# A change to a kernel

A Trainium2 kernel in Tile. Each change is traced through the code before it is run; then its result is given, and at the end why.

## The inputs

The reference program's inputs, by name, type and shape:

~~~text
x: float32 [16, 256, 256]
ctx_1024: float32 [16, 256, 256]
L0_attn_ln_w: float32 [256]
L0_attn_ln_b: float32 [256]
L0_attn_w_q: float32 [256, 256]
L0_attn_w_kv: float32 [256, 512]
L0_attn_w_o: float32 [256, 256]
L0_attn_theta: float32 []
L0_xattn_mlp_weight: float32 [1, 512]
L0_xattn_mlp_bias: float32 [1]
L0_ffn_gate_w: float32 [16, 256]
L0_ffn_w_gate: float32 [16, 256, 128]
L0_ffn_w_up: float32 [16, 256, 128]
L0_ffn_w_down: float32 [16, 128, 256]
L0_ffn_ws_gate: float32 [256, 128]
L0_ffn_ws_up: float32 [256, 128]
L0_ffn_ws_down: float32 [128, 256]
~~~

## The kernel

This version passes the check below. Parts that the changes do not touch are left out, as marked.

~~~python
import math
from contextlib import ExitStack
import numpy as np
import concourse.bass as bass
import concourse.tile as tile
from concourse import mybir
from concourse._compat import with_exitstack
from concourse.bass import ds, ts
from concourse.masks import make_identity
F32 = mybir.dt.float32
I32 = mybir.dt.int32
AF = mybir.ActivationFunctionType
ALU = mybir.AluOpType
AX = mybir.AxisListType
PSUM = bass.MemoryType.PSUM
P = 128
EPS = 1e-5
ROW = 264
HEADS, HD = 16, 16
TOP_SCALE = 2.5
FREQS_BASE = (
    0.0, 0.10897155106067657, 0.2773171067237854, 0.537386953830719,
    0.9391579627990723, 1.5598368644714355, 2.518697738647461, 4.000000953674316,
)
ROUND = 1.5 * 2.0**23
def two_pi_pieces():
    rest, pieces = 2 * math.pi, []
    for bits in (9, 21, 33):
        piece = math.floor(rest * 2.0**bits) / 2.0**bits
        pieces.append(piece)
        rest -= piece
    return pieces + [rest]
# ... lines 33 to 54 left out
):
    nc = tc.nc
    B, T, D = x.shape
    E, _, M = w_gate.shape
    KT = D // P
    TT = T // P
    NT = B * TT
    H2 = 2 * HEADS
    GRP = HEADS // 4
    VW = 32
    HALF = HD // 2
    const = ctx.enter_context(tc.tile_pool(name="const", bufs=1))
    xin = ctx.enter_context(tc.tile_pool(name="xin", bufs=2))
    x_all = const.tile([P, NT, D], F32, name="x_all")
    loaded = {}
    def load(b):
        nc.sync.dma_start(out=x_all[:, ts(b, TT)], in_=x[b].rearrange("(t p) d -> p t d", p=P))
        ct = xin.tile([P, TT, D], F32, tag="c", name=f"c_{b}")
        nc.sync.dma_start(out=ct, in_=ctx_1024[b].rearrange("(t p) d -> p t d", p=P))
        loaded[b] = ct
    load(0)
    theta_bc = const.tile([P, 1], F32, name="theta_bc")
    nc.sync.dma_start(out=theta_bc, in_=theta.partition_broadcast(P))
    lnw_sb = const.tile([P, KT], F32, name="lnw_sb")
    lnb_sb = const.tile([P, KT], F32, name="lnb_sb")
    with nc.allow_non_contiguous_dma(reason="a feature to a partition, once"):
        nc.sync.dma_start(out=lnw_sb, in_=ln_w.rearrange("(k p) -> p k", p=P))
        nc.sync.dma_start(out=lnb_sb, in_=ln_b.rearrange("(k p) -> p k", p=P))
    wqkv = const.tile([P, KT, 3 * D], F32, name="wqkv")
    nc.sync.dma_start(out=wqkv[:, :, 0:D], in_=w_q.rearrange("(k p) f -> p k f", p=P))
    nc.sync.dma_start(out=wqkv[:, :, D : 3 * D], in_=w_kv.rearrange("(k p) f -> p k f", p=P))
    mlp_bc = const.tile([P, 2 * D], F32, name="mlp_bc")
    nc.sync.dma_start(out=mlp_bc, in_=mlp_weight[0].partition_broadcast(P))
    bias_bc = const.tile([P, 1], F32, name="bias_bc")
    nc.sync.dma_start(out=bias_bc, in_=mlp_bias.partition_broadcast(P))
    wo_sb = const.tile([P, KT, D], F32, name="wo_sb")
    for k in range(KT):
        half = w_o[ts(k, P)].rearrange("(j two d) f -> two j d f", two=2, d=HD)
        for i in range(2):
            nc.sync.dma_start(out=wo_sb[ts(i, P // 2), k], in_=half[i])
    gate_sb = const.tile([E, D], F32, name="gate_sb")
    nc.sync.dma_start(out=gate_sb, in_=gate_w)
    wgu_sb = const.tile([P, E + 1, KT, 2, M], F32, name="wgu_sb")
    wd_sb = const.tile([M, E + 1, D], F32, name="wd_sb")
    def load_experts(part, parts):
        n = E // parts
        es = ds(part * n, n)
        for i, w in enumerate((w_gate, w_up)):
            for e in range(part * n, part * n + n):
                nc.sync.dma_start(
                    out=wgu_sb[:, e, :, i], in_=w[e].rearrange("(k p) m -> p k m", p=P)
                )
        nc.sync.dma_start(out=wd_sb[:, es], in_=w_down[es].rearrange("e m d -> m e d"))
        if part == 0:
            for i, w in enumerate((ws_gate, ws_up)):
                nc.sync.dma_start(
                    out=wgu_sb[:, E, :, i], in_=w.rearrange("(k p) m -> p k m", p=P)
                )
            nc.sync.dma_start(out=wd_sb[:, E], in_=ws_down)
    NB = (2 * NT * P + E * (P - 1)) // P
    listed = nc.dram_tensor("listed", [NB * P, ROW], F32, kind="Internal").ap()
    given = nc.dram_tensor("given", [2 * NT * P, D], F32, kind="Internal").ap()
    ident = const.tile([P, P], F32, name="ident")
    make_identity(nc, ident)
    ones = const.tile([P, T], F32, name="ones")
    nc.vector.memset(ones, 1.0)
    mask = const.tile([P, 2], F32, name="mask")
    for i in range(2):
        nc.vector.tensor_reduce(
            mask[:, i : i + 1], ident.rearrange("p (j two d) -> p two j d", two=2, d=HD)[:, i],
            AX.XY, ALU.add,
        )
    empty = const.tile([P, ROW], F32, name="empty")
    nc.gpsimd.memset(empty, 0.0)
    nc.gpsimd.memset(empty[:, D + 1 : D + 2].bitcast(I32), 2 * NT * P)
    def apart(ins, key):
        tc.declare_no_dep(ins.ins, group=key, reason="each choice of a token has a row of its own")
        tc.add_to_no_dep_group(key, ins.ins)
        return ins
    def behind(ins, others):
        for other in others:
            tc.add_manual_dep(
                ins.ins, other.ins.name,
                mybir.DependencyInfo(mybir.DependencyClass.Sync, mybir.DependencyReason.DATA),
                reason="reads what all of them wrote",
            )
    enlisted, gave = [], []
    def clear(part, parts):
        n0, n1 = NB * part // parts, NB * (part + 1) // parts
        nc.sync.dma_start(
            out=listed.rearrange("(n p) d -> p n d", p=P)[:, n0:n1],
            in_=empty.unsqueeze(1).to_broadcast([P, n1 - n0, ROW]),
        )
    dest = const.tile([P, NT, 2], I32, name="dest")
    nc.gpsimd.iota(dest, pattern=[[2 * P, NT], [1, 2]], base=0, channel_multiplier=2)
    def iota(name, shape, pattern, base, step):
        t = const.tile(shape, F32, name=name)
        nc.gpsimd.iota(
            t, pattern=pattern, base=base, channel_multiplier=step,
            allow_small_or_imprecise_dtypes=True,
        )
        return t
    rev = iota("rev", [P, E], [[-1, E]], E, 0)
    pcol = iota("pcol", [P, 1], [[0, 1]], 0, 1)
    tri = iota("tri", [P, P], [[1, P]], 0, 0)
    nc.vector.tensor_scalar(tri, tri, pcol, None, ALU.is_gt)
    count = const.tile([P, TT, E], F32, name="count")
    ends = const.tile([P, E], F32, name="ends")
    offs = const.tile([P, E], F32, name="offs")
    firsts = const.tile([P, E + 1], F32, name="firsts")
    for t in (count, ends, offs, firsts):
        nc.vector.memset(t, 0.0)
    owners = const.tile([P, B], F32, name="owners")
    steps = const.tile([P, E], F32, name="steps")
    nc.vector.memset(steps, 1.0)
    nc.vector.memset(steps[:, E - 1 : E], 1.0 - E)
    owner_row = const.tile([1, P], I32, name="owner_row")
    cosf = const.tile([P, TT, HALF, 2], F32, name="cosf")
    sinf = const.tile([P, TT, HALF, 2], F32, name="sinf")
    with tc.tile_pool(name="rope", bufs=1) as rp:
        def col(name):
            return rp.tile([P, 1], F32, name=name)
# ... lines 177 to 186 left out
        freqs = rp.tile([P, HALF], F32, name="freqs")
# ... lines 188 to 190 left out
        pos = rp.tile([P, TT], F32, name="pos")
# ... lines 192 to 195 left out
        def angles(name):
            return rp.tile([P, TT, HALF], F32, name=name)
# ... lines 198 to 220 left out
    h3T = const.tile([P, KT, NT * P], F32, name="h3T")
    gateT = const.tile([P, KT, E], F32, name="gateT")
    vaug_bufs = []
    for i in range(2):
        va = const.tile([P, TT, HEADS, VW], F32, name=f"vaug_{i}")
        nc.gpsimd.memset(va, 0.0)
        nc.gpsimd.memset(va[:, :, :, HD : HD + 1], 1.0)
        vaug_bufs.append(va)
    enc = const.tile([P, NT], F32, name="enc")
    neg_half = const.tile([P, TT], F32, name="neg_half")
    nc.vector.memset(neg_half, -0.5)
    with tc.tile_pool(name="work", bufs=2) as work, tc.tile_pool(
        name="small", bufs=4
    ) as small, tc.tile_pool(name="tiny", bufs=1) as tiny_p, tc.tile_pool(name="p_sc", bufs=2, space=PSUM) as p_sc, tc.tile_pool(
        name="p_av", bufs=2, space=PSUM
    ) as p_av, tc.tile_pool(name="p_t", bufs=2, space=PSUM) as p_t:
        def stats(src):
            mv = small.tile([P, TT, 2], F32, tag="mv", name="mv")
            for t in range(TT):
                st = small.tile([P, 6], F32, tag="st", name="st")
                nc.vector.bn_stats(st, src[:, t])
                nc.vector.bn_aggr(mv[:, t], st)
            return mv
        def rsqrt_eps(var):
            r = small.tile([P, TT], F32, tag="rs", name="rs")
            nc.gpsimd.tensor_scalar(r, var, 1.0, EPS, ALU.mult, ALU.add)
            nc.gpsimd.tensor_tensor(r, r, neg_half, ALU.pow)
            return r
        def normed(h, src, mv, r):
            neg = small.tile([P, TT], F32, tag="neg", name="neg")
            nc.gpsimd.tensor_scalar(neg, mv[:, :, 0], -1.0, 1.0, ALU.mult, ALU.mult)
            for t in range(TT):
                nc.gpsimd.tensor_scalar(
                    h[:, t, 0:D], src[:, t], neg[:, t : t + 1], r[:, t : t + 1], ALU.add, ALU.mult
                )
        class Sequence:
            def __init__(self, b):
                self.b = b
                self.x = x_all[:, ts(b, TT)]
            def norms(self, step):
                b = self.b
                if step == 0:
                    if b + 1 < B:
                        load(b + 1)
                    if b < 8:
                        load_experts(b, 8)
                    if 1 <= b < 4:
                        clear(b - 1, 3)
                    self.mv = stats(self.x)
                elif step == 1:
                    var = self.mv[:, :, 1]
                    r1 = rsqrt_eps(var)
                    v2 = small.tile([P, TT], F32, tag="v2", name="v2")
                    nc.gpsimd.tensor_tensor(v2, r1, r1, ALU.mult)
                    nc.gpsimd.tensor_tensor(v2, v2, var, ALU.mult)
                    r2 = rsqrt_eps(v2)
                    nc.gpsimd.tensor_tensor(r2, r2, r1, ALU.mult)
                    self.h = work.tile([P, TT, D], F32, tag="h", name="h")
                    normed(self.h, self.x, self.mv, r2)
                elif step == 2:
                    ct = loaded.pop(b)
                    for t in range(TT):
                        junk = work.tile([P, D], F32, tag="junk", name="junk_c")
                        nc.vector.scalar_tensor_tensor(
                            junk, ct[:, t], 1.0, mlp_bc[:, 0:D], ALU.mult, ALU.mult,
                            accum_out=enc[:, b * TT + t : b * TT + t + 1],
                        )
            def projections(self, step):
                if step == 0:
                    self.hT = work.tile([P, KT, T], F32, tag="hT", name="hT")
                    tp = p_t.tile([P, KT, T], F32, tag="t", name="tp_h")
                    for k in range(KT):
                        for t in range(TT):
                            nc.tensor.transpose(tp[:, k, ts(t, P)], self.h[:, t, ts(k, P)], ident)
                    for k in range(KT):
                        nc.scalar.activation(
                            self.hT[:, k], tp[:, k], AF.Identity,
                            bias=lnb_sb[:, k : k + 1], scale=lnw_sb[:, k : k + 1],
                        )
                    self.qkr = work.tile([P, TT, 2 * D], F32, tag="qkr", name="qkr", bufs=1)
                elif step in (1, 2):
                    self.project_qk(step - 1)
                elif step == 3:
                    self.va = va = vaug_bufs[self.b % 2]
                    pv = p_t.tile([P, TT, D], F32, tag="t", name="pv")
                    for t in range(TT):
                        for k in range(KT):
                            nc.tensor.matmul(
                                pv[:, t], lhsT=self.hT[:, k, ts(t, P)],
                                rhs=wqkv[:, k, 2 * D : 3 * D],
                                start=(k == 0), stop=(k == KT - 1),
                            )
                    for t in range(TT):
                        nc.scalar.copy(
                            va[:, t, :, 0:HD], pv[:, t].rearrange("p (h d) -> p h d", d=HD)
                        )
                elif step == 5:
                    self.qT = work.tile([P, KT, T], F32, tag="qT", name="qT")
                    nc.scalar.copy(self.qT, self.transposed(0))
                elif step == 6:
                    self.kT = kT = work.tile([P, 2, KT, T], F32, tag="kT", name="kT")
                    tp = self.transposed(D)
                    nc.scalar.activation(kT[:, 0], tp, AF.Copy, scale=mask[:, 0:1])
                    nc.vector.tensor_scalar(kT[:, 1], tp, mask[:, 1:2], None, ALU.mult)
            def project_qk(self, t):
                pq = p_t.tile([P, H2, HALF, 2], F32, tag="t", name="pq")
                pq_flat = pq.rearrange("p h i two -> p (h i two)")
                for k in range(KT):
                    nc.tensor.matmul(
                        pq_flat, lhsT=self.hT[:, k, ts(t, P)], rhs=wqkv[:, k, 0 : 2 * D],
                        start=(k == 0), stop=(k == KT - 1),
                    )
                rot = work.tile([P, H2, HD], F32, tag="rot", name="rot")
                m2 = work.tile([P, H2, HALF, 2], F32, tag="m2", name="m2")
                nc.vector.tensor_tensor(
                    rot, pq.rearrange("p h i two -> p h (i two)"),
                    cosf[:, t].rearrange("p i two -> p (i two)").unsqueeze(1)
                    .to_broadcast([P, H2, HD]),
                    ALU.mult,
                )
                nc.vector.tensor_tensor(
                    m2, pq[:, :, :, ::-1],
                    sinf[:, t].unsqueeze(1).to_broadcast([P, H2, HALF, 2]), ALU.mult,
                )
                nc.gpsimd.tensor_tensor(
                    self.qkr[:, t], rot.rearrange("p h d -> p (h d)"),
                    m2.rearrange("p h i two -> p (h i two)"), ALU.add,
                )
            def transposed(self, first):
                tp = p_t.tile([P, KT, T], F32, tag="t", name="tp_qk")
                for k in range(KT):
                    for t in range(TT):
                        nc.tensor.transpose(
                            tp[:, k, ts(t, P)], self.qkr[:, t, ds(first + k * P, P)], ident
                        )
                return tp
            def scores(self, g):
                scs = [p_sc.tile([P, 2, TT, T], F32, tag="sc", name=f"sc_{i}") for i in range(2)]
                for kt in range(TT):
                    for j in range(4):
                        rows = ts(j, 32)
                        nc.tensor.matmul(
                            scs[j // 2][:, j % 2, kt],
                            lhsT=self.kT[rows, g % 2, g // 2, ts(kt, P)],
                            rhs=self.qT[rows, g // 2],
                            start=True, stop=True,
                        )
                self.a = []
                for sc in scs:
                    a = work.tile([P, 2, TT, T], F32, tag="a", name="a", bufs=4)
                    nc.scalar.activation(a, sc, AF.Square, bias=1.0, scale=HD**-0.5)
                    self.a.append(a)
            def products(self, g, a):
                if g == 0:
                    self.xs = work.tile([P, GRP, T], F32, tag="xs", name="xs", bufs=1)
                if g % 2 == 0:
                    self.av = p_av.tile([P, 2, T], F32, tag="av", name="av")
                av = self.av
                for kt in range(TT):
                    for rhs in ("ones", "a"):
                        for j in range(4):
                            head = 8 * (g // 2) + 2 * j + g % 2
                            nc.tensor.matmul(
                                av[ts(j, 32), g % 2], lhsT=self.va[:, kt, head],
                                rhs=ones if rhs == "ones" else a[j // 2][:, j % 2, kt],
                                start=(kt == 0 and rhs == "ones"),
                                stop=(kt == TT - 1 and rhs == "a"),
                            )
                if g == 1:
                    nc.scalar.copy(self.xs[:, 0:2], av)
                elif g == 3:
                    nc.vector.tensor_copy(self.xs[:, 2:4], av)
            def rest(self, step):
                x1 = self.x
                if step in (2, 3):
                    self.normalise(step - 2)
                elif step == 5:
                    self.wvT = work.tile([P, KT, T], F32, tag="hT", name="wvT")
                    tp = p_t.tile([P, KT, T], F32, tag="t", name="tp_wv")
                    for k in range(KT):
                        for q in range(TT):
                            nc.tensor.transpose(
                                tp[:, k, ts(q, P)],
                                self.wv[:, q].rearrange("p h d -> p (h d)")[:, ts(k, P)], ident,
                            )
                    nc.scalar.copy(self.wvT, tp)
                elif step == 6:
                    py = p_t.tile([P, TT, D], F32, tag="t", name="py")
                    for q in range(TT):
                        for k in range(KT):
                            nc.tensor.matmul(
                                py[:, q], lhsT=self.wvT[:, k, ts(q, P)], rhs=wo_sb[:, k],
                                start=(k == 0), stop=(k == KT - 1),
                            )
                    nc.vector.tensor_tensor(x1, py, x1, ALU.add)
                    mv = stats(x1)
                    dec = small.tile([P, TT], F32, tag="dec", name="dec")
                    for t in range(TT):
                        junk = work.tile([P, D], F32, tag="junk", name="junk_d")
                        nc.vector.scalar_tensor_tensor(
                            junk, x1[:, t], mv[:, t, 0:1], mlp_bc[:, D : 2 * D],
                            ALU.subtract, ALU.mult, accum_out=dec[:, t : t + 1],
                        )
                    r = rsqrt_eps(mv[:, :, 1])
                    nc.gpsimd.tensor_tensor(dec, dec, r, ALU.mult)
                    nc.gpsimd.tensor_scalar(dec, dec, bias_bc, 0.0, ALU.add, ALU.add)
                    self.dec = dec
                elif step == 7:
                    pe = p_t.tile([P, T], F32, tag="t", name="pe")
                    for t in range(TT):
                        n = self.b * TT + t
                        nc.tensor.matmul(
                            pe[:, ts(t, P)], lhsT=enc[:, n : n + 1].to_broadcast([P, P]),
                            rhs=ident, start=True, stop=True,
                        )
                    for t in range(TT):
                        nc.vector.scalar_tensor_tensor(
                            x1[:, t], x1[:, t], self.dec[:, t : t + 1], pe, ALU.add, ALU.add
                        )
                    mv = stats(x1)
                    self.h3 = work.tile([P, TT, ROW], F32, tag="h3", name="h3", bufs=3)
                    normed(self.h3, x1, mv, rsqrt_eps(mv[:, :, 1]))
            def normalise(self, q):
                if q == 0:
                    self.wv = work.tile([P, TT, HEADS, HD], F32, tag="wv", name="wv", bufs=1)
                xt_ps = p_t.tile([P, HEADS, VW], F32, tag="t", name="xt_ps")
                for g in range(GRP):
                    nc.tensor.transpose(
                        xt_ps[:, ts(g, 4)].rearrange("p h d -> p (h d)"),
                        self.xs[:, g, ts(q, P)], ident,
                    )
                rec = small.tile([P, HEADS], F32, tag="rec", name="rec")
                nc.vector.reciprocal(rec, xt_ps[:, :, HD])
                nc.vector.tensor_tensor(
                    self.wv[:, q], xt_ps[:, :, 0:HD],
                    rec.unsqueeze(2).to_broadcast([P, HEADS, HD]), ALU.mult,
                )
            def route(self, step):
                if step == 2:
                    nc.vector.memset(self.h3[:, :, D + 2 : ROW], 0.0)
                    tp = p_t.tile([P, KT, T], F32, tag="t", name="tp_h3")
                    for k in range(KT):
                        for t in range(TT):
                            nc.tensor.transpose(tp[:, k, ts(t, P)], self.h3[:, t, ts(k, P)], ident)
                    nc.scalar.copy(h3T[:, :, ts(self.b, T)], tp)
                elif step == 3:
                    pl = p_t.tile([P, TT, E], F32, tag="t", name="pl")
                    for t in range(TT):
                        for k in range(KT):
                            nc.tensor.matmul(
                                pl[:, t], lhsT=h3T[:, k, ts(self.b * TT + t, P)],
                                rhs=gateT[:, k], start=(k == 0), stop=(k == KT - 1),
                            )
                    self.s = tiny_p.tile([P, TT, E], F32, tag="s", name="s")
                    nc.scalar.activation(self.s, pl, AF.Sigmoid)
                elif step == 4:
                    self.choose()
                elif step == 5:
                    self.ahead = p_t.tile([P, 2, TT, E], F32, tag="t", name="ahead")
                    for i, lhsT in enumerate((tri, ones[:, 0:P])):
                        nc.tensor.matmul(
                            self.ahead[:, i].rearrange("p t e -> p (t e)"), lhsT=lhsT,
                            rhs=self.both.rearrange("p t e -> p (t e)"), start=True, stop=True,
                        )
                    self.place()
                elif step == 6:
                    self.mark(0)
                elif step == 7:
                    self.enlist(0)
            def choose(self):
                s = self.s
                tops = tiny_p.tile([P, 2, TT], F32, tag="tops", name="tops")
                self.hots = []
                for i in range(2):
                    hot = tiny_p.tile([P, TT, E], F32, tag=f"hot_{i}", name="hot")
                    first = tiny_p.tile([P, TT], F32, tag="first", name="first")
                    nc.vector.tensor_reduce(tops[:, i], s, AX.X, ALU.max)
                    nc.vector.tensor_tensor(hot, s, wide(tops[:, i]), ALU.is_equal)
                    nc.vector.tensor_tensor(
                        hot, hot, rev.unsqueeze(1).to_broadcast([P, TT, E]), ALU.mult
                    )
                    nc.vector.tensor_reduce(first, hot, AX.X, ALU.max)
                    nc.vector.tensor_tensor(hot, hot, wide(first), ALU.is_equal)
                    if i == 0:
                        nc.vector.scalar_tensor_tensor(s, hot, -4.0, s, ALU.mult, ALU.add)
                    self.hots.append(hot)
                self.both = tiny_p.tile([P, TT, E], F32, tag="both", name="both")
                nc.vector.tensor_tensor(self.both, self.hots[0], self.hots[1], ALU.add)
                norm = tiny_p.tile([P, TT], F32, tag="norm", name="norm")
                nc.vector.scalar_tensor_tensor(
                    norm, tops[:, 0], 1e-20, tops[:, 1], ALU.add, ALU.add
                )
                nc.vector.reciprocal(norm, norm)
                self.weights = tiny_p.tile([P, 2, TT], F32, tag="weights", name="weights", bufs=2)
                nc.vector.scalar_tensor_tensor(
                    self.weights, tops, TOP_SCALE,
                    norm.unsqueeze(1).to_broadcast([P, 2, TT]), ALU.mult, ALU.mult,
                )
            def place(self):
                def tiny(name, shape):
                    return tiny_p.tile(shape, F32, tag=name, name=name)
                def tiles(ap):
                    return ap.unsqueeze(1).to_broadcast([P, TT, E])
                ahead = self.ahead
                rows, past = tiny("rows", [P, TT, E]), tiny("past", [P, TT, E])
                for t in range(1, TT):
                    nc.vector.tensor_tensor(
                        count[:, t], count[:, t - 1], ahead[:, 1, t - 1], ALU.add
                    )
                nc.vector.tensor_tensor(rows, ahead[:, 0], count, ALU.add)
                nc.vector.tensor_tensor(
                    count[:, 0], count[:, TT - 1], ahead[:, 1, TT - 1], ALU.add
                )
                nc.vector.tensor_tensor(past, rows, tiles(ends), ALU.is_ge)
                ends_new, taken = tiny("ends_new", [P, E]), tiny("taken", [P, E])
                nc.vector.tensor_scalar(
                    ends_new, count[:, 0], 1.0 / P, (P - 1.0) / (2 * P), ALU.mult, ALU.add
                )
                nc.vector.tensor_scalar(ends_new, ends_new, ROUND, ROUND, ALU.add, ALU.subtract)
                nc.vector.scalar_tensor_tensor(
                    taken, ends, -1.0 / P, ends_new, ALU.mult, ALU.add
                )
                nc.vector.tensor_copy(firsts[:, 0:1], firsts[:, E : E + 1])
                nc.vector.tensor_tensor_scan(
                    firsts[:, 1 : E + 1], ones[:, 0:E], taken, firsts[:, 0:1], ALU.mult, ALU.add
                )
                jump = tiny("jump", [P, E])
                nc.vector.scalar_tensor_tensor(
                    jump, firsts[:, 0:E], float(P), ends, ALU.mult, ALU.subtract
                )
                nc.vector.tensor_tensor(jump, jump, offs, ALU.subtract)
                nc.vector.tensor_tensor(past, past, tiles(jump), ALU.mult)
                nc.vector.tensor_tensor(rows, rows, tiles(offs), ALU.add)
                nc.vector.tensor_tensor(rows, rows, past, ALU.add)
                self.slots = tiny_p.tile([P, 2, TT], I32, tag="slots", name="slots", bufs=2)
                for i, hot in enumerate(self.hots):
                    nc.vector.tensor_tensor(hot, hot, rows, ALU.mult)
                    with nc.allow_low_precision(reason="whole numbers below 2**24"):
                        nc.vector.tensor_reduce(self.slots[:, i], hot, AX.X, ALU.add)
                nc.vector.scalar_tensor_tensor(jump, taken, 0.0, jump, ALU.is_gt, ALU.mult)
                nc.vector.tensor_tensor(offs, offs, jump, ALU.add)
                nc.vector.tensor_scalar(ends, ends_new, float(P), None, ALU.mult)
                junk = tiny("junk_o", [P, E])
                nc.vector.scalar_tensor_tensor(
                    junk, firsts[:, 1 : E + 1], pcol, steps, ALU.is_le, ALU.mult,
                    accum_out=owners[:, self.b : self.b + 1],
                )
            def mark(self, i):
                n = ts(self.b, TT)
                nc.vector.tensor_copy(self.h3[:, :, D], self.weights[:, i])
                nc.vector.tensor_copy(self.h3[:, :, D + 1].bitcast(I32), dest[:, n, i])
            def enlist(self, i):
                for t in range(TT):
                    ins = nc.gpsimd.indirect_dma_start(
                        out=listed,
                        out_offset=bass.IndirectOffsetOnAxis(
                            ap=self.slots[:, i, t : t + 1], axis=0
                        ),
                        in_=self.h3[:, t], in_offset=None,
                        bounds_check=NB * P - 1, oob_is_err=False,
                    )
                    enlisted.append(apart(ins, "listed"))
            def second(self, step):
                if step == 1:
                    self.mark(1)
                elif step == 2:
                    self.enlist(1)
        def wide(ap):
            return ap.unsqueeze(2).to_broadcast([P, TT, E])
        TB = 4
        def shared_hidden(blk):
            ps = p_sc.tile([P, 2, TB * P], F32, tag="sc", name="shared_ps")
            for i in range(2):
                for k in range(KT):
                    nc.tensor.matmul(
                        ps[:, i], lhsT=wgu_sb[:, E, k, i], rhs=h3T[:, k, ts(blk, TB * P)],
                        start=(k == 0), stop=(k == KT - 1),
                    )
            hid = work.tile([P, 2, TB * P], F32, tag="a", name="shared", bufs=4)[:, 0]
            nc.scalar.activation(hid, ps[:, 0], AF.Sigmoid)
            nc.vector.tensor_tensor(hid, hid, ps[:, 0], ALU.mult)
            nc.vector.tensor_tensor(hid, hid, ps[:, 1], ALU.mult)
            shared[blk] = hid
        def shared_out(blk):
            hid = shared.pop(blk)
            for half in range(TB // 2):
                eo = p_av.tile([P, 2, D], F32, tag="av", name="shared_eo")
                for i in range(2):
                    nc.tensor.matmul(
                        eo[:, i], lhsT=hid[:, ts(2 * half + i, P)], rhs=wd_sb[:, E],
                        start=True, stop=True,
                    )
                acc = x_all[:, ds(blk * TB + 2 * half, 2)]
                nc.vector.tensor_tensor(acc, acc, eo, ALU.add)
        shared = {}
        n_blk = NT // TB
        fill = [(shared_hidden, 0)]
        for blk in range(1, n_blk):
            fill += [(shared_hidden, blk), (shared_out, blk - 1)]
        fill.append((shared_out, n_blk - 1))
        slots = [(B + 1, s) for s in (3, 5, 7)] + [(B + 2, s) for s in (0, 2, 4, 5, 7)]
        slots += [(B + 3, s) for s in (1, 3, 5, 7)] + [(B + 4, s) for s in (3, 4, 5, 6)]
        tpg = p_t.tile([P, KT, E], F32, tag="t", name="tp_g")
        for k in range(KT):
            nc.tensor.transpose(tpg[:, k], gate_sb[:, ts(k, P)], ident[:E, :E])
        nc.vector.tensor_copy(gateT, tpg)
        seqs, pending = {}, None
        for i in range(B + 5):
            if i < B:
                seqs[i] = Sequence(i)
            a, p, c, r, h, l = (seqs.get(i - lag) for lag in range(6))
            for step in range(8):
                if step % 2 == 0:
                    if c:
                        c.scores(step // 2)
                else:
                    if pending:
                        s, g, squares = pending
                        s.products(g, squares)
                    pending = (c, step // 2, c.a) if c else None
                if l:
                    l.second(step)
                if r:
                    r.rest(step)
                if p:
                    p.projections(step)
                if h:
                    h.route(step)
                if a:
                    a.norms(step)
                if (i, step) in slots:
                    run, blk = fill.pop(0)
                    run(blk)
                if i == B + 4 and step == 2:
                    total = small.tile([P, 1], F32, tag="total", name="total")
                    nc.vector.tensor_reduce(total, owners, AX.X, ALU.add)
                    po = p_t.tile([1, P], F32, tag="t", name="po")
                    nc.tensor.transpose(po, total, ident)
                    nc.vector.tensor_copy(owner_row, po)
            seqs.pop(i - 5, None)
        assert not fill
    out_t = out.rearrange("b (t p) d -> p (b t) d", p=P)
    given_t = given.rearrange("(n p c) d -> p n c d", p=P, c=2)
    with tc.tile_pool(name="ew", bufs=3) as ew, tc.tile_pool(
        name="p_e", bufs=2, space=PSUM
    ) as p_e:
        class Block:
            def __init__(self, i):
                self.i = i
                self.rows = ew.tile([P, ROW], F32, tag="rows", name="block", bufs=10)
                ins = nc.sync.dma_start(out=self.rows, in_=listed[ts(i, P)])
                behind(ins, enlisted)
                enlisted.clear()
            def turn(self):
                tp = p_e.tile([P, KT, P], F32, tag="tp", name="tp_e")
                for k in range(KT):
                    nc.tensor.transpose(tp[:, k], self.rows[:, ts(k, P)], ident)
                self.rowsT = ew.tile([P, KT, P], F32, tag="rowsT", name="rowsT")
                nc.scalar.copy(self.rowsT, tp)
            def hidden(self, e):
                self.e = e
                gu = p_e.tile([P, 2 * M], F32, tag="gu", name="gu")
# ... lines 683 to 688 left out
                self.hid = ew.tile([P, M], F32, tag="hid", name="hid")
# ... lines 690 to 694 left out
            def turn_hidden(self):
                th = p_e.tile([P, M], F32, tag="th", name="th")
                nc.tensor.transpose(th, self.hid, ident)
                self.hidT = ew.tile([M, P], F32, tag="hidT", name="hidT")
                nc.vector.tensor_copy(self.hidT, th)
            def give(self):
                eo = p_e.tile([P, D], F32, tag="eo", name="eo")
# ... lines 702 to 706 left out
                got = ew.tile([P, D], F32, tag="got", name="got", bufs=6)
# ... lines 708 to 717 left out
        def finish(b):
            got = ew.tile([P, TT, 2, D], F32, tag="sum", name="sum")
            ins = nc.sync.dma_start(out=got, in_=given_t[:, ts(b, TT)])
            tc.add_to_no_dep_group("given", ins.ins)
            behind(ins, gave)
            gave.clear()
            acc = x_all[:, ts(b, TT)]
            for c in range(2):
                nc.vector.tensor_tensor(acc, acc, got[:, :, c], ALU.add)
            nc.sync.dma_start(out=out_t[:, ts(b, TT)], in_=acc)
        AHEAD = 8
# ... lines 729 to 756 left out
_INS = [
# ... lines 758 to 761 left out
def kernel(**inputs):
# ... lines 763 to 766 left out
    for name in _INS:
# ... lines 768 to 771 left out
        args.append(
            nc.dram_tensor(
# ... lines 774 to 777 left out
    args.append(nc.dram_tensor("out_dram", shape, F32, kind="ExternalOutput").ap())
# ... lines 779 to 783 left out
~~~

## The check

Each version is built for the chip and then run in the instruction-level simulator with its race detector on. The run must end, and the outputs must be finite and agree with the reference within bounds. A version can fail by a data race, a semaphore race, a deadlock, NaN or inf, wrong values, a read of memory that it has not written, or a refusal by the build. The simulator fills memory that was never written with NaN and refuses most reads of bytes that still belong to an earlier tile. Tile gives a tile its slot at its first write; tiles of one tag take their slots in the order in which the code first writes them, while other ready work may be reordered; a deadlock over slots is found when the kernel is built.

## Change 1, to the kernel above

~~~diff
--- before.py
+++ after.py
@@ -92,8 +92,6 @@
         half = w_o[ts(k, P)].rearrange("(j two d) f -> two j d f", two=2, d=HD)
         for i in range(2):
             nc.sync.dma_start(out=wo_sb[ts(i, P // 2), k], in_=half[i])
-    gate_sb = const.tile([E, D], F32, name="gate_sb")
-    nc.sync.dma_start(out=gate_sb, in_=gate_w)
     wgu_sb = const.tile([P, E + 1, KT, 2, M], F32, name="wgu_sb")
     wd_sb = const.tile([M, E + 1, D], F32, name="wd_sb")
     def load_experts(part, parts):
@@ -116,7 +114,7 @@
     given = nc.dram_tensor("given", [2 * NT * P, D], F32, kind="Internal").ap()
     ident = const.tile([P, P], F32, name="ident")
     make_identity(nc, ident)
-    ones = const.tile([P, T], F32, name="ones")
+    ones = const.tile([P, P], F32, name="ones")
     nc.vector.memset(ones, 1.0)
     mask = const.tile([P, 2], F32, name="mask")
     for i in range(2):
@@ -124,9 +122,6 @@
             mask[:, i : i + 1], ident.rearrange("p (j two d) -> p two j d", two=2, d=HD)[:, i],
             AX.XY, ALU.add,
         )
-    empty = const.tile([P, ROW], F32, name="empty")
-    nc.gpsimd.memset(empty, 0.0)
-    nc.gpsimd.memset(empty[:, D + 1 : D + 2].bitcast(I32), 2 * NT * P)
     def apart(ins, key):
         tc.declare_no_dep(ins.ins, group=key, reason="each choice of a token has a row of its own")
         tc.add_to_no_dep_group(key, ins.ins)
@@ -139,7 +134,7 @@
                 reason="reads what all of them wrote",
             )
     enlisted, gave = [], []
-    def clear(part, parts):
+    def clear(empty, part, parts):
         n0, n1 = NB * part // parts, NB * (part + 1) // parts
         nc.sync.dma_start(
             out=listed.rearrange("(n p) d -> p n d", p=P)[:, n0:n1],
@@ -226,14 +221,15 @@
         nc.gpsimd.memset(va, 0.0)
         nc.gpsimd.memset(va[:, :, :, HD : HD + 1], 1.0)
         vaug_bufs.append(va)
+    enc_rows = nc.dram_tensor("enc_rows", [B, T], F32, kind="Internal").ap()
     enc = const.tile([P, NT], F32, name="enc")
     neg_half = const.tile([P, TT], F32, name="neg_half")
     nc.vector.memset(neg_half, -0.5)
     with tc.tile_pool(name="work", bufs=2) as work, tc.tile_pool(
         name="small", bufs=4
     ) as small, tc.tile_pool(name="tiny", bufs=1) as tiny_p, tc.tile_pool(name="p_sc", bufs=2, space=PSUM) as p_sc, tc.tile_pool(
-        name="p_av", bufs=2, space=PSUM
-    ) as p_av, tc.tile_pool(name="p_t", bufs=2, space=PSUM) as p_t:
+        name="p_av", bufs=1, space=PSUM
+    ) as p_av, tc.tile_pool(name="p_t", bufs=3, space=PSUM) as p_t:
         def stats(src):
             mv = small.tile([P, TT, 2], F32, tag="mv", name="mv")
             for t in range(TT):
@@ -253,6 +249,10 @@
                 nc.gpsimd.tensor_scalar(
                     h[:, t, 0:D], src[:, t], neg[:, t : t + 1], r[:, t : t + 1], ALU.add, ALU.mult
                 )
+        gate_sb = None
+        empty = work.tile([P, TT, ROW], F32, tag="h3", name="empty", bufs=3)[:, 0]
+        nc.gpsimd.memset(empty, 0.0)
+        nc.gpsimd.memset(empty[:, D + 1 : D + 2].bitcast(I32), 2 * NT * P)
         class Sequence:
             def __init__(self, b):
                 self.b = b
@@ -265,7 +265,7 @@
                     if b < 8:
                         load_experts(b, 8)
                     if 1 <= b < 4:
-                        clear(b - 1, 3)
+                        clear(empty, b - 1, 3)
                     self.mv = stats(self.x)
                 elif step == 1:
                     var = self.mv[:, :, 1]
@@ -280,10 +280,15 @@
                 elif step == 2:
                     ct = loaded.pop(b)
                     for t in range(TT):
-                        junk = work.tile([P, D], F32, tag="junk", name="junk_c")
+                        junk = work.tile([P, D], F32, tag="junk", name="junk_c", bufs=1)
                         nc.vector.scalar_tensor_tensor(
                             junk, ct[:, t], 1.0, mlp_bc[:, 0:D], ALU.mult, ALU.mult,
                             accum_out=enc[:, b * TT + t : b * TT + t + 1],
+                        )
+                elif step == 4:
+                    with nc.allow_non_contiguous_dma(reason="a word to a token"):
+                        nc.sync.dma_start(
+                            out=enc_rows[b].rearrange("(t p) -> p t", p=P), in_=enc[:, ts(b, TT)]
                         )
             def projections(self, step):
                 if step == 0:
@@ -292,15 +297,17 @@
                     for k in range(KT):
                         for t in range(TT):
                             nc.tensor.transpose(tp[:, k, ts(t, P)], self.h[:, t, ts(k, P)], ident)
+                    self.hsum = small.tile([P, KT], F32, tag="hsum", name="hsum")
                     for k in range(KT):
                         nc.scalar.activation(
                             self.hT[:, k], tp[:, k], AF.Identity,
                             bias=lnb_sb[:, k : k + 1], scale=lnw_sb[:, k : k + 1],
+                            accum_out=self.hsum[:, k : k + 1],
                         )
                     self.qkr = work.tile([P, TT, 2 * D], F32, tag="qkr", name="qkr", bufs=1)
                 elif step in (1, 2):
                     self.project_qk(step - 1)
-                elif step == 3:
+                elif step == 7:
                     self.va = va = vaug_bufs[self.b % 2]
                     pv = p_t.tile([P, TT, D], F32, tag="t", name="pv")
                     for t in range(TT):
@@ -314,10 +321,10 @@
                         nc.scalar.copy(
                             va[:, t, :, 0:HD], pv[:, t].rearrange("p (h d) -> p h d", d=HD)
                         )
-                elif step == 5:
+                elif step == 4:
                     self.qT = work.tile([P, KT, T], F32, tag="qT", name="qT")
                     nc.scalar.copy(self.qT, self.transposed(0))
-                elif step == 6:
+                elif step == 5:
                     self.kT = kT = work.tile([P, 2, KT, T], F32, tag="kT", name="kT")
                     tp = self.transposed(D)
                     nc.scalar.activation(kT[:, 0], tp, AF.Copy, scale=mask[:, 0:1])
@@ -354,20 +361,32 @@
                             tp[:, k, ts(t, P)], self.qkr[:, t, ds(first + k * P, P)], ident
                         )
                 return tp
+            def sum_values(self):
+                ps = p_t.tile([P, HEADS, HD], F32, tag="t", name="ps_vsum")
+                for k in range(KT):
+                    nc.tensor.matmul(
+                        ps.rearrange("p h d -> p (h d)"),
+                        lhsT=self.hsum[:, k : k + 1].to_broadcast([P, P]),
+                        rhs=wqkv[:, k, 2 * D : 3 * D],
+                        start=(k == 0), stop=(k == KT - 1),
+                    )
+                self.vsum = work.tile([P, HEADS, HD], F32, tag="vsum", name="vsum", bufs=2)
+                for i in range(2):
+                    nc.scalar.copy(
+                        self.vsum[:, ts(i, 8)].rearrange("p (two j) d -> p two j d", two=2),
+                        ps[:, ts(i, 8)].rearrange("p (j two) d -> p two j d", two=2),
+                    )
             def scores(self, g):
-                scs = [p_sc.tile([P, 2, TT, T], F32, tag="sc", name=f"sc_{i}") for i in range(2)]
+                self.a = []
                 for kt in range(TT):
+                    sc = p_sc.tile([P, 4, T], F32, tag="sc", name="sc")
                     for j in range(4):
                         rows = ts(j, 32)
                         nc.tensor.matmul(
-                            scs[j // 2][:, j % 2, kt],
-                            lhsT=self.kT[rows, g % 2, g // 2, ts(kt, P)],
-                            rhs=self.qT[rows, g // 2],
-                            start=True, stop=True,
-                        )
-                self.a = []
-                for sc in scs:
-                    a = work.tile([P, 2, TT, T], F32, tag="a", name="a", bufs=4)
+                            sc[:, j], lhsT=self.kT[rows, g % 2, g // 2, ts(kt, P)],
+                            rhs=self.qT[rows, g // 2], start=True, stop=True,
+                        )
+                    a = work.tile([P, 4, T], F32, tag="a", name="a", bufs=4)
                     nc.scalar.activation(a, sc, AF.Square, bias=1.0, scale=HD**-0.5)
                     self.a.append(a)
             def products(self, g, a):
@@ -377,24 +396,27 @@
                     self.av = p_av.tile([P, 2, T], F32, tag="av", name="av")
                 av = self.av
                 for kt in range(TT):
-                    for rhs in ("ones", "a"):
-                        for j in range(4):
-                            head = 8 * (g // 2) + 2 * j + g % 2
-                            nc.tensor.matmul(
-                                av[ts(j, 32), g % 2], lhsT=self.va[:, kt, head],
-                                rhs=ones if rhs == "ones" else a[j // 2][:, j % 2, kt],
-                                start=(kt == 0 and rhs == "ones"),
-                                stop=(kt == TT - 1 and rhs == "a"),
-                            )
+                    for j in range(4):
+                        head = 8 * (g // 2) + 2 * j + g % 2
+                        nc.tensor.matmul(
+                            av[ts(j, 32), g % 2], lhsT=self.va[:, kt, head],
+                            rhs=a[kt][:, j],
+                            start=(kt == 0), stop=(kt == TT - 1),
+                        )
                 if g == 1:
                     nc.scalar.copy(self.xs[:, 0:2], av)
                 elif g == 3:
                     nc.vector.tensor_copy(self.xs[:, 2:4], av)
             def rest(self, step):
                 x1 = self.x
+                if step == 0:
+                    self.enc_row = work.tile([P, T], F32, tag="enc_row", name="enc_row", bufs=1)
+                    nc.sync.dma_start(
+                        out=self.enc_row, in_=enc_rows[self.b].partition_broadcast(P)
+                    )
                 if step in (2, 3):
                     self.normalise(step - 2)
-                elif step == 5:
+                elif step == 4:
                     self.wvT = work.tile([P, KT, T], F32, tag="hT", name="wvT")
                     tp = p_t.tile([P, KT, T], F32, tag="t", name="tp_wv")
                     for k in range(KT):
@@ -404,7 +426,7 @@
                                 self.wv[:, q].rearrange("p h d -> p (h d)")[:, ts(k, P)], ident,
                             )
                     nc.scalar.copy(self.wvT, tp)
-                elif step == 6:
+                elif step == 5:
                     py = p_t.tile([P, TT, D], F32, tag="t", name="py")
                     for q in range(TT):
                         for k in range(KT):
@@ -416,7 +438,7 @@
                     mv = stats(x1)
                     dec = small.tile([P, TT], F32, tag="dec", name="dec")
                     for t in range(TT):
-                        junk = work.tile([P, D], F32, tag="junk", name="junk_d")
+                        junk = work.tile([P, D], F32, tag="junk", name="junk_d", bufs=1)
                         nc.vector.scalar_tensor_tensor(
                             junk, x1[:, t], mv[:, t, 0:1], mlp_bc[:, D : 2 * D],
                             ALU.subtract, ALU.mult, accum_out=dec[:, t : t + 1],
@@ -425,14 +447,8 @@
                     nc.gpsimd.tensor_tensor(dec, dec, r, ALU.mult)
                     nc.gpsimd.tensor_scalar(dec, dec, bias_bc, 0.0, ALU.add, ALU.add)
                     self.dec = dec
-                elif step == 7:
-                    pe = p_t.tile([P, T], F32, tag="t", name="pe")
-                    for t in range(TT):
-                        n = self.b * TT + t
-                        nc.tensor.matmul(
-                            pe[:, ts(t, P)], lhsT=enc[:, n : n + 1].to_broadcast([P, P]),
-                            rhs=ident, start=True, stop=True,
-                        )
+                elif step == 6:
+                    pe = self.enc_row
                     for t in range(TT):
                         nc.vector.scalar_tensor_tensor(
                             x1[:, t], x1[:, t], self.dec[:, t : t + 1], pe, ALU.add, ALU.add
@@ -450,20 +466,24 @@
                         self.xs[:, g, ts(q, P)], ident,
                     )
                 rec = small.tile([P, HEADS], F32, tag="rec", name="rec")
-                nc.vector.reciprocal(rec, xt_ps[:, :, HD])
+                nc.vector.tensor_scalar(rec, xt_ps[:, :, HD], float(T), None, ALU.add)
+                nc.vector.reciprocal(rec, rec)
                 nc.vector.tensor_tensor(
-                    self.wv[:, q], xt_ps[:, :, 0:HD],
+                    self.wv[:, q], xt_ps[:, :, 0:HD], self.vsum, ALU.add
+                )
+                nc.vector.tensor_tensor(
+                    self.wv[:, q], self.wv[:, q],
                     rec.unsqueeze(2).to_broadcast([P, HEADS, HD]), ALU.mult,
                 )
             def route(self, step):
-                if step == 2:
+                if step == 3:
                     nc.vector.memset(self.h3[:, :, D + 2 : ROW], 0.0)
                     tp = p_t.tile([P, KT, T], F32, tag="t", name="tp_h3")
                     for k in range(KT):
                         for t in range(TT):
                             nc.tensor.transpose(tp[:, k, ts(t, P)], self.h3[:, t, ts(k, P)], ident)
                     nc.scalar.copy(h3T[:, :, ts(self.b, T)], tp)
-                elif step == 3:
+                elif step == 4:
                     pl = p_t.tile([P, TT, E], F32, tag="t", name="pl")
                     for t in range(TT):
                         for k in range(KT):
@@ -473,19 +493,18 @@
                             )
                     self.s = tiny_p.tile([P, TT, E], F32, tag="s", name="s")
                     nc.scalar.activation(self.s, pl, AF.Sigmoid)
-                elif step == 4:
+                elif step == 5:
                     self.choose()
-                elif step == 5:
+                elif step == 6:
                     self.ahead = p_t.tile([P, 2, TT, E], F32, tag="t", name="ahead")
-                    for i, lhsT in enumerate((tri, ones[:, 0:P])):
+                    for i, lhsT in enumerate((tri, ones)):
                         nc.tensor.matmul(
                             self.ahead[:, i].rearrange("p t e -> p (t e)"), lhsT=lhsT,
                             rhs=self.both.rearrange("p t e -> p (t e)"), start=True, stop=True,
                         )
                     self.place()
-                elif step == 6:
+                elif step == 7:
                     self.mark(0)
-                elif step == 7:
                     self.enlist(0)
             def choose(self):
                 s = self.s
@@ -596,7 +615,8 @@
                         ps[:, i], lhsT=wgu_sb[:, E, k, i], rhs=h3T[:, k, ts(blk, TB * P)],
                         start=(k == 0), stop=(k == KT - 1),
                     )
-            hid = work.tile([P, 2, TB * P], F32, tag="a", name="shared", bufs=4)[:, 0]
+            hid = work.tile([P, 4, T], F32, tag="a", name="shared", bufs=4)[:, 0:2]
+            hid = hid.rearrange("p a t -> p (a t)")
             nc.scalar.activation(hid, ps[:, 0], AF.Sigmoid)
             nc.vector.tensor_tensor(hid, hid, ps[:, 0], ALU.mult)
             nc.vector.tensor_tensor(hid, hid, ps[:, 1], ALU.mult)
@@ -604,7 +624,7 @@
         def shared_out(blk):
             hid = shared.pop(blk)
             for half in range(TB // 2):
-                eo = p_av.tile([P, 2, D], F32, tag="av", name="shared_eo")
+                eo = p_t.tile([P, 2, D], F32, tag="t", name="shared_eo")
                 for i in range(2):
                     nc.tensor.matmul(
                         eo[:, i], lhsT=hid[:, ts(2 * half + i, P)], rhs=wd_sb[:, E],
@@ -620,11 +640,19 @@
         fill.append((shared_out, n_blk - 1))
         slots = [(B + 1, s) for s in (3, 5, 7)] + [(B + 2, s) for s in (0, 2, 4, 5, 7)]
         slots += [(B + 3, s) for s in (1, 3, 5, 7)] + [(B + 4, s) for s in (3, 4, 5, 6)]
-        tpg = p_t.tile([P, KT, E], F32, tag="t", name="tp_g")
-        for k in range(KT):
-            nc.tensor.transpose(tpg[:, k], gate_sb[:, ts(k, P)], ident[:E, :E])
-        nc.vector.tensor_copy(gateT, tpg)
+        def router_weights(step):
+            nonlocal gate_sb
+            if step == 0:
+                gate_sb = work.tile([P, D], F32, tag="junk", name="gate_sb", bufs=1)[:E]
+                nc.sync.dma_start(out=gate_sb, in_=gate_w)
+            elif step == 1:
+                tpg = p_t.tile([P, KT, E], F32, tag="t", name="tp_g")
+                for k in range(KT):
+                    nc.tensor.transpose(tpg[:, k], gate_sb[:, ts(k, P)], ident[:E, :E])
+                nc.vector.tensor_copy(gateT, tpg)
         seqs, pending = {}, None
+        order = ctx.enter_context(ExitStack())
+        order.enter_context(tc.manual_schedule(engines={mybir.EngineType.PE}))
         for i in range(B + 5):
             if i < B:
                 seqs[i] = Sequence(i)
@@ -638,16 +666,22 @@
                         s, g, squares = pending
                         s.products(g, squares)
                     pending = (c, step // 2, c.a) if c else None
+                if p and step != 4:
+                    p.projections(step)
+                if c and step == 0:
+                    c.sum_values()
+                if r:
+                    r.rest(step)
+                if h:
+                    h.route(step)
+                if p and step == 4:
+                    p.projections(step)
                 if l:
                     l.second(step)
-                if r:
-                    r.rest(step)
-                if p:
-                    p.projections(step)
-                if h:
-                    h.route(step)
                 if a:
                     a.norms(step)
+                if i == 1 and step >= 6:
+                    router_weights(step - 6)
                 if (i, step) in slots:
                     run, blk = fill.pop(0)
                     run(blk)
@@ -658,6 +692,7 @@
                     nc.tensor.transpose(po, total, ident)
                     nc.vector.tensor_copy(owner_row, po)
             seqs.pop(i - 5, None)
+        order.close()
         assert not fill
     out_t = out.rearrange("b (t p) d -> p (b t) d", p=P)
     given_t = given.rearrange("(n p c) d -> p n c d", p=P, c=2)
~~~

### Trace

1. The diff, hunk by hunk.
 - `gate_sb` and `empty` leave `const`. `ones` shrinks from [P, T] to [P, P]. `clear` takes `empty` as an argument.
 - `enc_rows` [B, T] is a new DRAM tensor.
 - PSUM: `p_av` goes from 2 to 1 bufs, `p_t` from 2 to 3.
 - `empty` becomes slice `[:, 0]` of a `work` tile, tag "h3".
 - `junk` is bufs=1 everywhere. `norms` step 4 stores `enc` to `enc_rows`.
 - `projections`: `hsum` comes through `accum_out`; values move from step 3 to 7, qT from 5 to 4, kT from 6 to 5.
 - `sum_values` and `vsum` are new.
 - `scores`: one `sc` [P, 4, T] per kt, indexed by j; `a` has the same shape.
 - `products`: the `ones` matmuls go.
 - `rest`: `enc_row` DMA at step 0; the other steps move one earlier; the `pe` matmuls go.
 - `normalise` adds T and `vsum`. `route` steps move one later.
 - `shared_out` moves to `p_t`, tag "t". `router_weights` runs at i=1. PE gets `manual_schedule`, and the calls within a step are reordered.

2. Sizes. D = HEADS*HD = 256, so KT=2. `hid` as `[:, 0:2]` of [P, 4, T] must hold TB*P = 512 words, and `pe` is [P, T] against x1 of D, so T=256 and TT=2. The 16 entries of `slots` equal 2*n_blk, so n_blk=8, NT=32, B=16.

3. PSUM banks. `sc` is 4*256*4 = 4096 B, 2 banks, times 2 bufs = 4. `av` is 2048 B, 1 bank. "t" is 2048 B, 3 bufs = 3. The total is 8 of 8 banks. `shared_ps` is also 4096 B. It fits.

4. SBUF per partition. Removed: ones 512, empty 1056, gate 1024, one junk slot 1024, together 3616 B. Added: enc_row 1024, vsum 2048, hsum 4*32 = 128, together 3200 B. The total shrinks by 416 B.

5. Is the new attention arithmetic equal? Before, the weights were 1 + a. Now `av` holds the sum of a*v, and the ones column at HD holds the sum of a. The removed part adds T to the denominator (`float(T)` = 256) and the sum of v to the numerator. `hsum` sums hT over all 256 tokens, and `lhsT=hsum...to_broadcast([P, P])` puts hsum·Wv on every partition. Order: xs position 4g+j holds head 8*(g//2)+2j+g%2. `vsum` position 8i+4two+j takes head 8i+2j+two, with g=2i+two. They agree. `hsum` is written by the activation before `sum_values` reads it.

6. Is `enc_row` equal to the old `pe`? `enc_rows[b, t*128+p]` receives `enc[p, b*TT+t]`, the same token order as `pe[:, ts(t, P)]`. The store is at i=b step 4, the load at i=b+3 step 0. Dependencies through DRAM are tracked, as for `listed` between `clear` and the scatters. The one slot is read last at step 6, before the next load at step 0.

7. Could the fixed PE order deadlock over slots?
 - "hT", 2 bufs: hT is live from step 0 to 7, and wvT from step 4 to 5, read by `py`. Two are live at most, and the next hT comes after step 7.
 - qT and kT(b) are written at i=b+1 steps 4 and 5, and the last scores of b-2 were at i=b step 6.
 - `av`, one slot: written at step 3 (g=0), copied out after g=1 at step 5; next use at step 7, copied at the next step 1, then step 3 again. `xs` is read at steps 2 and 3 and rewritten at 5.
 - vsum(b) lives from i=b+2 step 0 to i=b+3 step 3: two live, bufs=2. hsum has four.
 - "a" and "sc" at i=17: products(0) at step 3 frees two a slots. Block 0's `hid` takes one and a4 the other; a5 waits for products(1) at step 5. In between, PE only issues scores(2), whose banks come from finished activations and `shared_ps`. At step 6 the four a slots are held, but both new sc tiles can still be written, and products(2) at step 7 frees slots.
 No cycle is found.

8. Values buffer: `vaug_bufs[b % 2]` is written at i=b+1 step 7, first read at i=b+2 step 3 and last at i=b+3 step 1. Its next write is at i=b+3 step 7. `products` stands before `projections` in the step. Ordered.

9. `empty`: both memsets cover what `clear` reads, at i=1, 2 and 3 step 0. h3 tiles start at i=3 step 6 in a tag of 3, and each lives to i=b+5 step 2; the next-but-one starts at i=b+5 step 6. `gate_sb` in "junk" is written at i=1 step 6 and transposed at step 7; the next junk is at i=2 step 2. `gateT` is first read at i=4 step 4. `nonlocal` finds `gate_sb = None` in the enclosing function.

10. Routing: choose 5, place 6, mark and enlist 7, then mark(1) and enlist(1) at i+1 steps 1 and 2, before the next weights and slots, which have 2 bufs. Block 7 is computed at (B+4, 4), after route(15) at B+3 step 3.

11. Operands: `xt_ps + vsum` takes one PSUM and one SBUF input. The reads of `enc_row` and x1 both start at partition 0. `ones[:, 0:E]` and `ones` as lhsT fit [P, P].

12. Which banks do the score matmuls write? `rows = ts(j, 32)` gives lhsT and rhs K=32 starting at partition 32j, so j=0..3 are four different row tiles. Before, `scs[j // 2][:, j % 2, kt]` put j at offset (j%2)*2*256*4 = 2048*(j%2) B of its own 4096 B tile: four banks, one per row tile, and kt=1 came back with the same row tile to the same bank. Now `sc[:, j]` puts j=0 at bytes 0-1023 and j=1 at 1024-2047, both in bank 0 of the tile; j=2 and j=3 share bank 1.

13. Does anything order j=0 and j=1? They are neighbours on PE, with disjoint columns and no wait between them, and `manual_schedule` only fixes issue order. The Trainium skill's PSUM page says that different row tiles may not access one bank at the same time, that hardware does not arbitrate, and that two such writes to one bank × quadrant raise PSUM_COLLISION (measured). Its TensorE page says that such row tiles run concurrently, starting about 4 ns apart. M=128, so both write all four quadrants. N=256 columns far exceeds that gap. Tile gives two TensorE instructions queue order only, which does not cover row tiles.

14. `products` also tiles, but by column: K=128, and outputs at `av[ts(j, 32)]` sit in separate quadrants of one bank, which is allowed. Each column tile's start flag clears only its own quadrant's bits.

15. Weighing. Slots, values and space close. The open fault is step 12: every `scores(g)`, the first at i=2 step 0, has two row tiles writing one bank with nothing between them. It holds on every schedule. The forecast is a PSUM bank conflict; the doubt is whether the detector models row tiles sharing a bank.

Verdict before the run: it fails with a data race (chance of passing: 27 in 100).

### Result

The version failed with a data race.

~~~text
PsumBankConflict: PSUM bank conflict (core 0): PE WRITE(sc_345) and the earlier PE WRITE(sc_345) both use PSUM bank 0, partitions 0-31, and nothing orders them: the earlier instruction is PE instruction #23 and engine PE is only synchronized with PE instructions through #16. PSUM collision: two Tensor Engine matmuls from different row tiles (stationary operands at SBUF partitions 0 and 32, tiling mode 32x128) write the same PSUM bank quadrant (partitions 0-127 and 0-127) without ordering. The PE array runs different row tiles of one tiling mode concurrently; on trn2 this is NRT error 1004 (PSUM_COLLISION) at 4 or more fp32 columns per matmul and silently wrong sums at 1-2 columns.
Prior Instruction I-346 :  PE Matmult wait:S[Activation_49]>=6 out=[dt.float32@sc_345_set:[[1024, 128], [1, 256]]] in=[dt.float32@qT_316_set:[[512, 32], [1, 256]], dt.float32@kT_324_set:[[1024, 32], [1, 128]]] start_tensor_calc=True stop_tensor_calc=True tile_size=(32, 128) tile_position=(0, 0) 
Current Instruction I-347 :  PE Matmult out=[dt.float32@sc_345_set+256:[[1024, 128], [1, 256]]] in=[dt.float32@qT_316_set+16384:[[512, 32], [1, 256]], dt.float32@kT_324_set+32768:[[1024, 32], [1, 128]]] start_tensor_calc=True stop_tensor_calc=True tile_size=(32, 128) tile_position=(32, 0) 
~~~

## Trying a fix

Steps 12 and 13 found it. I-346 and I-347 are j=0 and j=1 of one kt: tile positions (0, 0) and (32, 0), written to `sc_345_set` and `sc_345_set+256`, both in bank 0. A repair can give each row tile its own bank within the four that `p_sc` holds.

~~~diff
--- before.py
+++ after.py
@@ -378,14 +378,16 @@
                     )
             def scores(self, g):
-                self.a = []
+                scs = [p_sc.tile([P, 2, TT, T], F32, tag="sc", name=f"sc_{i}") for i in range(2)]
                 for kt in range(TT):
-                    sc = p_sc.tile([P, 4, T], F32, tag="sc", name="sc")
                     for j in range(4):
                         rows = ts(j, 32)
                         nc.tensor.matmul(
-                            sc[:, j], lhsT=self.kT[rows, g % 2, g // 2, ts(kt, P)],
+                            scs[j // 2][:, j % 2, kt],
+                            lhsT=self.kT[rows, g % 2, g // 2, ts(kt, P)],
                             rhs=self.qT[rows, g // 2], start=True, stop=True,
                         )
-                    a = work.tile([P, 4, T], F32, tag="a", name="a", bufs=4)
+                self.a = []
+                for sc in scs:
+                    a = work.tile([P, 2, TT, T], F32, tag="a", name="a", bufs=4)
                     nc.scalar.activation(a, sc, AF.Square, bias=1.0, scale=HD**-0.5)
                     self.a.append(a)
@@ -401,5 +403,5 @@
                         nc.tensor.matmul(
                             av[ts(j, 32), g % 2], lhsT=self.va[:, kt, head],
-                            rhs=a[kt][:, j],
+                            rhs=a[j // 2][:, j % 2, kt],
                             start=(kt == 0), stop=(kt == TT - 1),
                         )
~~~

Each j now has a 2048 B bank of its own; only kt=0 and kt=1 of the same row tile share one. Tile sizes, the 8 banks and the four a slots stay. The new risk is that both sc tiles are needed before either activation: at i=17 steps 4 and 6 their slots come from earlier activations and `shared_ps`, so the fixed PE order still reaches the products that free a slots. A second fault hidden by the first remains possible. Chance of passing: 83 in 100.

The patched version passed the check.

The pass confirms that one bank per row tile removes the conflict, and shows no second fault that the first one hid. The patched version was not run on a chip. It cures the fault and leaves the banks and the a slots as counted. It gives up the split by kt: the last score matmul that the first `activation` reads is now the sixth of the group's eight in PE order, not the fourth. The printed code shows no other place to mend.

## Why change 1 failed

Two matmuls from different row tiles of one tiling mode may not write one PSUM bank × quadrant with nothing ordering them, even at disjoint columns. The rule is in the Trainium skill's PSUM page and in the message. Before the change `scs[j // 2][:, j % 2, kt]` protected these lines: each j had a 2 KiB bank of its own.

The message gives error 1004 at 4 or more fp32 columns per matmul, and here there are 256. This kernel on a chip: not run.

The trace in hindsight. Steps 12 and 13 decided it, with the right pair, banks and rule. Two phrases of step 1 are false. "the other steps move one earlier": in `rest`, `if step in (2, 3)` stays; only 5, 6 and 7 become 4, 5 and 6. "`route` steps move one later": `self.enlist(0)` stays at step 7; only the steps before it shift. A phrase of step 7 is false too: "In between, PE only issues scores(2)". At i=17 step 4 PE also issues the transposes of `rest(4)` and the matmuls of `route(4)`, before `products(1)` at step 5; they take tag "t" tiles, and step 7 does not weigh them. None of the three touches the finding. Step 6 rests on an assumption about how DRAM accesses to `enc_rows` are tracked. The result settles step 15's doubt: the detector does model row tiles sharing a bank. The patched version keeps the rest of the change, so its pass supports steps 3 to 11 and 14 in the simulator, though the slot argument of step 7 was run with the two sc tiles of a group split by j, not by kt.

To carry over. When a PSUM tile's layout changes under matmuls whose operands start at different 32-partition offsets, work out the bank of each row tile's output. Queue order on PE does not protect two row tiles of one tiling mode that write the same bank and quadrant.
